# A change to a kernel

A Trainium2 kernel in raw Bass. Each change is traced through the code before it is run; then its result is given, and at the end why.

## The inputs

The reference program's inputs, by name, type and shape:

~~~text
L0_attn_x: float32 [1, 2048, 128]
L0_attn_Wq: float32 [128, 128]
L0_attn_Wk: float32 [128, 128]
L0_attn_Wv: float32 [128, 128]
L0_attn_Wo: float32 [128, 128]
L0_attn_gamma: float32 [128]
L0_attn_beta: float32 [128]
L0_ffn_ln1_w: float32 [128]
L0_ffn_ln2_w: float32 [128]
L0_ffn_Wq: float32 [128, 128]
L0_ffn_bq: float32 [128]
L0_ffn_Wk: float32 [128, 32]
L0_ffn_bk: float32 [32]
L0_ffn_Wv: float32 [128, 32]
L0_ffn_bv: float32 [32]
L0_ffn_qn_w: float32 [8]
L0_ffn_kn_w: float32 [8]
L0_ffn_Wg: float32 [8, 8]
L0_ffn_bg: float32 [8]
L0_ffn_Wo: float32 [128, 128]
L0_ffn_bo: float32 [128]
L0_ffn_Wr: float32 [128, 8]
L0_ffn_br: float32 [8]
L0_ffn_W1: float32 [8, 128, 512]
L0_ffn_b1: float32 [8, 512]
L0_ffn_W2: float32 [8, 256, 128]
L0_ffn_b2: float32 [8, 128]
~~~

## The kernel

This version passes the check below. Parts that the changes do not touch are left out, as marked.

~~~python
import numpy as np
from contextlib import ExitStack
import concourse.bass as bass
from concourse import mybir
F32 = mybir.dt.float32
BF16 = mybir.dt.bfloat16
ALU = mybir.AluOpType
ACT = mybir.ActivationFunctionType
AX = mybir.AxisListType.X
P = 128
S = 2048
T = S // P
NH, HD = 16, 8
NKV = 4
HG = 4
NA = NH // HG
NG = 2 * NA
CH = 512
NC = S // CH
BPC = CH // P
NE, HID = 8, 256
SCALE = float(HD) ** -0.5
PARTS = 3
STACK = PARTS * PARTS * HD
SHIFT = 96
NEG = -1.0e30
BOUND = 80.0
ORDER = list(range(NC))[::-1]
STEPS = [(c, kb) for c in ORDER for kb in range(BPC * (c + 1))]
NS = len(STEPS)
TILES = 2 * NS
RING = 8
LAG = 2
ITEMS = [(qb, kc) for qb in range(BPC, T)[::-1] for kc in range(1, qb // BPC + 1)[::-1]]
ITEMS += [(qb, 0) for qb in range(BPC, T)[::-1]]
LATE_ITEMS = len(ITEMS)
FIRST_NEEDED = next(i for i, (qb, kc) in enumerate(ITEMS) if kc == 0)
ITEMS += [(qb, 0) for qb in range(BPC)]
UNITS = len(ITEMS) * HG
DIAG = 2 * T
EARLY = NS - BPC - 1
SLOT_GROUP = [0, 1, NA, 2, NA + 1, 3, NA + 2, NA + 3]
FFN_BESIDE = "ffn"
PAIRS = NG // 2 - 1
HEAD = 4
LAST_MAX = NS - 6
SHIFT_PARTS, SHIFT_TURN = LAST_MAX + 1, LAST_MAX + 3
def place(i, side):
    return i + (NA - 1) * (1 - side)
def step_width(s):
    c, kb = STEPS[s]
    return CH - max(0, kb - BPC * c) * P
def item_width(i):
    qb, kc = ITEMS[i]
    return (qb % BPC + 1) * P if kc == qb // BPC else CH
def spread(steps):
    total, work = sum(step_width(s) for s in steps), HG * sum(map(item_width, range(len(ITEMS))))
    out, u, done, own = [], 0, 0, 0
    for n, s in enumerate(steps):
        own += step_width(s)
        mine = []
        while u < UNITS and (n == len(steps) - 1 or done * total < own * work):
            mine.append((u // HG, u % HG))
            done += item_width(u // HG)
            u += 1
        out.append(mine)
    return out
PAIR_STEPS = [s for s in range(HEAD, NS)] + [s for s in range(LAST_MAX + 1)]
PAIR_SPREAD = spread(PAIR_STEPS)
SPREAD = {"first": [[]] * HEAD + PAIR_SPREAD[:NS - HEAD],
# ... lines 71 to 73 left out
def maxima_of(peeled, side):
    return ("whole", "none")[side] if peeled else ("first", "second")[side]
def units_at(kind, s):
    u = SPREAD[kind][s] if s < NS else []
    a = (len(u) + 3) // 4
    b = a + (len(u) + 2) // 4
    return u[:a], u[a:b], u[b:]
def takes_shift(peeled, side):
    return side == (0 if peeled else 1)
def stream(i, peeled, stage):
    for s in range(HEAD, NS):
        stage(i, 0, s, peeled)
    for s in range(NS):
        stage(i, 1, s, peeled)
    for s in range(HEAD):
        if not peeled:
            stage(i, 2, s, peeled)
    for s in range(NS, NS + LAG + 1):
        if peeled:
            stage(i, 1, s, peeled)
def behind(side, s, d):
    return (side, s - d) if s >= d else (side - 1, s - d + NS)
def chunk_end(c):
    return max(s for s in range(NS) if STEPS[s][0] == c)
def ending(s):
    return next((c for c in ORDER if chunk_end(c) == s), None)
def turn_use(i, side, c, peeled):
    k = ORDER.index(c)
    later = takes_shift(peeled, side) and chunk_end(c) + LAG + 1 > SHIFT_TURN
    return (2 * NC + 1) * i + (NC + (1 if peeled else 0)) * side + k + (1 if later else 0)
def shift_use(i, peeled):
    before = sum(1 for c in ORDER if chunk_end(c) + LAG + 1 <= SHIFT_TURN)
    return (2 * NC + 1) * i + (0 if peeled else NC) + before
USES = NC * NG + NA
def diag_index(s):
    return sum(1 for c, kb in STEPS[:s] if kb >= BPC * c)
R_B1, R_GAMMA, R_BETA, R_LN1, R_LN2, R_BG, R_QN, R_KN = 0, 32, 33, 34, 35, 36, 37, 38
NROWS = 39
U_W, U_X, U_A, U_P, U_F = 0, 2, 6, 14, 30
NSRC = 16
SLOTS = 4
F_O, F_G, F_W, F_H, F_R, F_T, F_END = 0, 4, 8, 12, 16, 17, 21
FFN_STEP = {F_O: 4, F_G: 8, F_W: 12, F_H: 22, F_R: 27, F_T: 31}
NORM_STEP = 16
B_L, B_S, B_END = 0, 4, 8
EX0, PV0 = 2, RING // 2
NLOAD = 2 * PARTS
def source_use(n):
    return U_A + n if n < NSRC // 2 else U_F + n - NSRC // 2
def reads(u):
    return u + 1 if u < U_X else u + 1 - NC
def ffn_bank(step):
    for first, at in FFN_STEP.items():
        n = 1 if first == F_R else NC
        if at <= step < at + n:
            return first, step - at
    return None, None
def downs(k):
    return k + 1 + k // (2 * NE)
def build(nc, x, aWq, aWk, aWv, aWo, gamma, beta, ln1, ln2, Wq, bq, Wk, bk, Wv, bv, qn, kn, Wg, bg,
          Wo, bo, Wr, br, W1, b1, W2, b2, rope_cos, rope_sin, out):
    with ExitStack() as ctx:
        def sb(name, shape, dt=F32):
            return ctx.enter_context(nc.sbuf_tensor(name, shape, dt))
        def sem(name):
            return ctx.enter_context(nc.semaphore(name))
        XN = sb("XN", [P, T, P])
        MB = sb("MB", [P, 2, HG, S], BF16)
        QA = sb("QA", [P, 2, HG, S], BF16)
        KA = sb("KA", [P, 2, HG, S], BF16)
        PR = sb("PR", [P, RING, 2, CH])
        VX = sb("VX", [P, NG, T, HG * HD])
        VA = sb("VA", [P, 2, T, HG, 32])
        AO = sb("AO", [P, NG, T, HG * HD])
        WT = sb("WT", [P, 4, P])
        WN = sb("WN", [P, P + 192])
        WQKV = sb("WQKV", [P, 192])
        WO1 = sb("WO1", [P, P])
        WRS = sb("WRS", [P, NE])
        WG = sb("WG", [P, P])
        B2S = sb("B2S", [NE, P])
        ROWS = sb("ROWS", [R_QN, P])
        COLS = sb("COLS", [P, NROWS])
        QKVB = sb("QKVB", [P, 192])
        BOB = sb("BOB", [P, P])
        BRB = sb("BRB", [P, NE])
        QKN = sb("QKN", [P, 2, HD])
        COS = sb("COS", [P, T, HD // 2])
        SIN = sb("SIN", [P, T, HD // 2])
        ID = sb("ID", [P, P])
        IDB = sb("IDB", [P, P], BF16)
        CM = sb("CM", [P, P], BF16)
        SEL = sb("SEL", [NE, NE, P], BF16)
        RANK = sb("RANK", [P, NE])
        QKM = sb("QKM", [P, 2])
        KNS = sb("KNS", [P, 1])
        MHALF = sb("MHALF", [P, T])
        NBG = sb("NBG", [P, 1])
        QNX = sb("QNX", [1, 2, P])
        BN = sb("BN", [P, T, 6])
        MV = sb("MV", [P, T, 2])
        ST = sb("ST", [P, 8, T])
        MP = sb("MP", [P, HG * T, NC])
        NM = sb("NM", [P, HG * T])
        NMR = sb("NMR", [P, 2, HG * T], BF16)
        MROW = sb("MROW", [2 * HG * T, P], BF16)
        OT = sb("OT", [P, 2, CH])
        RL = sb("RL", [P, 2, BPC, HG])
        MX = sb("MX", [P, 2, T])
# ... lines 183 to 185 left out
        XT = mbf[:, 6144:8192]
        XTF = mbf[:, 0:S]
        SP3 = mbf[:, 4096:4096 + SLOTS * PARTS * CH // 2].bitcast(BF16)\
            .rearrange("p (a i n) -> p a i n", a=SLOTS, i=PARTS)
        RES = OT
        prf = PR[:, :, :, :].rearrange("p a b c -> p (a b c)")
        SELF = prf[0:NE, 0:NE * P].rearrange("p (e n) -> p e n", e=NE)
        WIN = prf[:, 1024:1536].rearrange("p (a n) -> p a n", a=4)
        QF = prf[:, 0:4096].rearrange("p (a t n) -> p a t n", a=2, t=T)
        RT = prf[:, 5120:5120 + 2560].rearrange("p (t h d) -> p t h d", t=T, h=NH + NKV)
        RTMP = prf[:, 2560:2560 + 2560].rearrange("p (a t h d) -> p a t h d", a=2, t=T, h=NH + NKV)
        SQF = prf[:, 0:2560].rearrange("p (t h d) -> p t h d", t=T, h=NH + NKV)
        aof = AO[:, :, :, :].rearrange("p g t n -> p (g t n)")
        QKV1 = aof[:, 0:T * 192].rearrange("p (t n) -> p t n", t=T)
        HS = aof[:, T * 192:T * 192 + 3 * T * (NH + NKV)].rearrange("p (a n) -> p a n", a=3)
        def quarters(stack, b):
            f = stack[:, b, :, :].rearrange("p h s -> p (h s)").bitcast(F32)
            return f[:, 0:S], f[:, S:2 * S]
        def by_tile(f):
            return f.rearrange("p (t n) -> p t n", t=T)
        OG, O1T = quarters(QA, 0)
        O2N, GT = by_tile(OG), OG
        X2, H2 = map(by_tile, quarters(KA, 0))
        GE = VA[:, 0, :, :, :].rearrange("p t h n -> p (t h n)")
        LG = O1T[:, 0:4 * T * NE].rearrange("p (a t e) -> p a t e", a=4, t=T)
        OHT = GE[0:NE, :]
        OHB = OG[0:NE, 0:S // 2].bitcast(BF16)
        SO_, YT = quarters(QA, 1)
        LNO_, LNT = quarters(KA, 1)
        SO, LNO = by_tile(SO_), by_tile(LNO_)
        XR = LNO
        PS = ctx.enter_context(nc.psum_tensor("PS", [P, 8, CH], F32))
        TB = PS[:, 7, :]
        TBH = PS[:, 7, :].bitcast(BF16)
        def parts_tensor(name, tokens):
            return nc.dram_tensor(name, [PARTS, NG, HD, HG, tokens], BF16, kind="Internal").ap()
        QP = {"first": parts_tensor("q_first", CH), "late": parts_tensor("q_late", S - CH)}
        KP = {"first": parts_tensor("k_first", CH), "late": parts_tensor("k_late", S - CH)}
        SH = nc.dram_tensor("shift_rows", [NG, 2, HG, T, P], BF16, kind="Internal").ap()
# ... lines 225 to 270 left out
        s_oe = sem("outputs_read")
        s_t = sem("transposes_ready")
        s_tr = sem("transposes_read")
        s_ch = sem("maxima_reduced")
        s_rl = sem("denominators_inverted")
        s_wgz = sem("gate_weight_zeroed")
        s_h2 = sem("ffn_tile_normed")
        s_nm = sem("shift_parts_ready")
        s_ff = sem("ffn_bank_filled")
        s_fu = sem("ffn_bank_read")
        s_ms = sem("ffn_mean_squares_ready")
        s_rs = sem("ffn_scales_ready")
        s_ng = sem("gate_bias_negated")
        s_bt = sem("back_bank_filled")
        s_br = sem("back_bank_read")
        s_ln = sem("ln_operand_ready")
        s_sig = sem("gate_sigmoid_ready")
        s_oh = sem("onehot_ready")
        s_u = sem("expert_up_ready")
        s_us = sem("expert_sigmoid_ready")
        s_ua = sem("expert_act_ready")
        s_mb = sem("expert_mask_ready")
        s_dn = sem("expert_down_done")
        s_yt = sem("y_copied")
        s_yn = sem("y_turned")
# ... lines 296 to 299 left out
        def bcast_rows(v, n):
            return v.rearrange("(a n) -> a n", a=1).broadcast_to([P, n])
        def o_first(t):
            return AO[:, NA:NG, t, :]
        def row(v):
            return v.rearrange("(a n) -> a n", a=1)
# ... lines 306 to 320 left out
        def rope(table):
            return table[:, :, :].unsqueeze(2).broadcast_to([P, T, NH + NKV, h2])
        block = ctx.enter_context(nc.Block())
        @block.sync
        def _(sp):
            xv = x[0].rearrange("(t p) n -> p t n", p=P)
            for c in range(4):
                sp.dma_start(XN[:, 4 * c:4 * c + 4, :], xv[:, 4 * c:4 * c + 4, :]).then_inc(s_x[c], 16)
            sp.wait_ge(s_w, 16 * len(first_weights))
            for dst, src in rope_weights:
                sp.dma_start(dst, src).then_inc(s_rw, 16)
# ... lines 332 to 348 left out
            def load(q, k, g, piece, landed):
                r, at = PARTS * HD, slice(0, CH) if piece == "first" else slice(CH, S)
                for j in range(PARTS):
                    sp.dma_start(q[r * j:r * (j + 1), :, at],
                                 QP[piece][:, g].rearrange("i d h s -> i d (h s)")).then_inc(landed, 16)
                    sp.dma_start(k[r * j:r * (j + 1), :, at],
                                 KP[piece][j, g].rearrange("d h s -> d (h s)").unsqueeze(0)
                                 .broadcast_to([PARTS, HD, HG * (at.stop - at.start)])).then_inc(landed, 16)
            def load_late(j):
                load(QA[:, j % 2], KA[:, j % 2], SLOT_GROUP[j], "late", s_late[j % 2])
            def load_first(j):
                load(QA[:, j % 2], KA[:, j % 2], SLOT_GROUP[j], "first", s_ld[j % 2])
                if SLOT_GROUP[j] < NA:
                    load_shift(j)
            def load_shift(j):
                sp.dma_start(QA[SHIFT:SHIFT + 2, j % 2, :, :],
                             SH[SLOT_GROUP[j]].rearrange("i h t s -> i h (t s)")).then_inc(s_ld[j % 2], 16)
            def load_max(m, piece, landed):
                load(MB[:, 0], MB[:, 1], NA + m, piece, landed)
# ... lines 368 to 375 left out
            for j in range(NG):
# ... lines 377 to 394 left out
                if j == 2 * PAIRS:
                    sp.wait_ge(s_mm, UNITS * NA)
                    sp.dma_start(W1S, W1.rearrange("e d f -> d e f")).then_inc(s_moe, 16)
                    sp.dma_start(W2S, W2.rearrange("e (m p) d -> p e m d", p=P)).then_inc(s_moe, 16)
            sp.wait_ge(s_bt, B_L + NC)
            sp.dma_start(XR[:, :, :], xv).then_inc(s_xr, 16)
            ov = out[0].rearrange("(t p) n -> p t n", p=P)
            for c in range(NC):
                sp.wait_ge(s_o, c + 1)
                sp.dma_start(ov[:, 4 * c:4 * c + 4, :], H2[:, 4 * c:4 * c + 4, :]).then_inc(s_out, 16)
            sp.wait_ge(s_out, 16 * NC)
        @block.gpsimd
        def _(gp):
            n = [0]
            def link(ins):
                n[0] += 1
                ins.then_inc(s_g, 1)
                gp.wait_ge(s_g, n[0])
# ... lines 413 to 430 left out
            link(gp.memset(KA[SHIFT:SHIFT + 2, :, :, :].rearrange("p a h s -> p (a h s)"), 1.0))
            gp.sem_inc(s_zero, 1)
            link(gp.memset(VA[:, :, :, :, :].rearrange("p a t h n -> p (a t h) n"), 0.0))
            link(gp.memset(VA[:, :, :, :, HD:HD + 1].rearrange("p a t h n -> p (a t h) n"), 1.0))
            gp.wait_ge(s_fr, reads(U_F - 1))
            qk = QKV1[:, :, 0:160].rearrange("p t (h d) -> p t h d", d=HD)
            r2, tmp = RT[:, :, :, h2:HD], RTMP[:, 1, :, :, :]
            gp.wait_ge(s_rw, 16 * len(rope_weights))
            link(gp.tensor_tensor(r2, qk[:, :, :, 0:h2], rope(SIN), ALU.mult))
            link(gp.tensor_tensor(tmp, qk[:, :, :, h2:HD], rope(COS), ALU.mult))
            gp.tensor_tensor(r2, r2, tmp, ALU.add).then_inc(s_r2, 1)
            gp.wait_ge(s_qf, 1)
            for g in range(NKV):
                gp.tensor_copy(QF[:, 1, :, g * HG * HD:(g + 1) * HG * HD].rearrange("p t (d h) -> p t d h", h=HG),
                               RT[:, :, NH + g, :].unsqueeze(3).broadcast_to([P, T, HD, HG])).then_inc(s_kf, 1)
            for g in range(NKV):
                v = QKV1[:, :, 160 + g * HD:160 + (g + 1) * HD]
                gp.tensor_copy(VX[:, (g + NA - 1) % NA, :, :].rearrange("p t (h d) -> p t h d", h=HG),
                               v.unsqueeze(2).broadcast_to([P, T, HG, HD])).then_inc(s_vx, 1)
            def build_values(at, b):
                gp.tensor_copy(VA[:, b, :, :, 0:HD],
                               VX[:, bass.ds(at, 1), :, :].rearrange("p o t (h d) -> p (o t) h d", h=HG))\
                  .then_inc(s_va, 1)
            gp.wait_ge(s_vx, NKV)
            build_values(place(0, 0), 0)
            build_values(place(0, 1), 1)
            gp.wait_ge(s_xt, NC)
            gp.wait_ge(s_wl, 16 * (len(later_weights) + NH))
            for t in range(T):
                gp.tensor_tensor(XN[:, t, :], XN[:, t, :], BOB[:, :], ALU.add).then_inc(s_kf, 1)
            gp.wait_ge(s_vc, T)
            def slot(i, side, following):
                g = 2 * i + side
                for s, (c, kb) in enumerate(STEPS):
                    if following is FFN_BESIDE and s == NORM_STEP:
                        gp.wait_ge(s_ms, 1)
                        gp.tensor_tensor(ST[:, 7, :], ST[:, 6, :], MHALF[:, :], ALU.pow).then_inc(s_rs, 1)
                    if kb < BPC * c:
                        continue
                    for p in range(2):
                        tile = 2 * s + p
                        gp.wait_ge(s_ex, EX0 + TILES * g + tile + 1)
                        v = PR[:, tile % RING, :, 0:P]
                        gp.sem_inc(s_seen, 1)
                        gp.affine_select(out=v, in_=v, compare_op=ALU.is_ge, fill=0.0, base=0,
                                         pattern=[[0, 2], [1, P]], channel_multiplier=-1).then_inc(s_mk, 1)
                if isinstance(following, int) or following is not FFN_BESIDE and following is not None:
                    gp.wait_ge(s_pv, PV0 + NS * (g + 1))
                    build_values(following, side)
            with gp.Fori(0, PAIRS - 1) as i:
                slot(i, 0, place(i + 1, 0))
                slot(i, 1, place(i + 1, 1))
            slot(PAIRS - 1, 0, NG - 2)
            slot(PAIRS - 1, 1, NG - 1)
            slot(PAIRS, 0, None)
            gp.wait_ge(s_pv, PV0 + NS * (NG - 1))
            gp.wait_ge(s_tr, 1 + turn_use(PAIRS, 0, ORDER[0], True))
            gp.tensor_copy(O2N[:, :, 0:HG * HD], AO[:, NA - 1, :, :]).then_inc(s_o2, 1)
            gp.tensor_copy(O2N[:, :, HG * HD:P].rearrange("p t (g n) -> p t g n", g=NA - 1),
                           AO[:, 0:NA - 1, :, :].rearrange("p g t n -> p t g n")).then_inc(s_o2, 1)
            slot(PAIRS, 1, FFN_BESIDE)
        @block.scalar
        def _(act):
            for dst, src in first_weights:
                act.dma_start(dst, src).then_inc(s_w, 16)
            act.sem_inc(s_ex, EX0)
            act.wait_ge(s_var, 1)
            act.activation(ST[:, 1, :], ST[:, 0, :], ACT.Sqrt).then_inc(s_std, 1)
            act.wait_ge(s_w, 16 * len(first_weights))
            for a in range(2):
                act.activation(QNX[0:1, a, :].rearrange("p (g d h) -> p g d h", g=NA, d=HD),
                               QKN[0:1, a, :].unsqueeze(1).unsqueeze(3).broadcast_to([1, NA, HD, HG]),
                               ACT.Copy).then_inc(s_qx, 1)
            act.wait_ge(s_var, 2)
            act.activation(ST[:, 3, :], ST[:, 2, :], ACT.Sqrt).then_inc(s_std, 1)
            for c in range(NC):
                act.wait_ge(s_ft, U_X + c + 1)
                act.activation(XTF[:, c * CH:(c + 1) * CH], PS[:, (U_X + c) % 8, :], ACT.Copy).then_inc(s_xt, 1)
            def factor(n):
                return (1.0, SCALE, COLS[:, R_QN:R_QN + 1], KNS[:, 0:1])[n // 4]
            def first_part(n):
                act.wait_ge(s_ft, source_use(n) + 1)
                if n >= SLOTS:
                    act.wait_ge(s_wr[n % SLOTS], 16 * (n // SLOTS))
                act.activation(SP3[:, n % SLOTS, 0, :], PS[:, source_use(n) % 8, :], ACT.Copy, scale=factor(n))\
                   .then_inc(s_hi, 1)
            def second_part(n):
                act.wait_ge(s_res, n + 1)
                act.activation(SP3[:, n % SLOTS, 1, :], RES[:, n % 2, :], ACT.Copy).then_inc(s_mid, 1)
            def split(sources):
                for n in sources:
                    first_part(n)
                    if n > sources[0]:
                        second_part(n - 1)
                second_part(sources[-1])
# ... lines 526 to 536 left out
            act.activation(HS[:, 1, :], HS[:, 0, :], ACT.Sqrt).then_inc(s_std, 1)
            split(range(NSRC // 2, NSRC))
            def slot(g, with_gate):
                for s, (c, kb) in enumerate(STEPS):
                    q0 = max(0, kb - BPC * c) * P
                    for p in range(2):
                        tile = 2 * s + p
                        if p == 0:
                            act.wait_ge(s_pv, NS * g + s + 1)
                        act.wait_ge(s_sc, TILES * g + tile + 1)
                        act.activation(PR[:, tile % RING, :, 0:CH - q0],
                                       PS[:, 2 * p:2 * p + 2, 0:CH - q0], ACT.Exp).then_inc(s_ex, 1)
                    first, k = ffn_bank(s - 1)
                    if with_gate and first == F_G:
                        act.wait_ge(s_ng, 1)
                        act.wait_ge(s_ff, F_G + k + 1)
                        act.activation(GE[:, k * CH:(k + 1) * CH], PS[:, 4 + (F_G + k) % 2, :], ACT.Exp,
                                       bias=NBG[:, 0:1], scale=-1.0).then_inc(s_sig, 1)
            with act.Fori(0, PAIRS) as i:
                slot(2 * i, False)
                slot(2 * i + 1, False)
            slot(2 * PAIRS, False)
            slot(2 * PAIRS + 1, True)
            act.wait_ge(s_var, 4)
            act.activation(ST[:, 5, :], ST[:, 4, :], ACT.Sqrt).then_inc(s_std, 1)
            act.wait_ge(s_br, B_END)
            for c in range(NC):
                for e in range(NE):
                    for m in range(2):
# ... lines 566 to 571 left out
                act.wait_ge(s_f, c + 1)
                act.activation(H2[:, 4 * c:4 * c + 4, :], X2[:, 4 * c:4 * c + 4, :], ACT.Sigmoid).then_inc(s_fs, 1)
        @block.tensor
        def _(pe):
            def front(u):
                if U_X <= u - 8 < U_A:
                    pe.wait_ge(s_xt, u - 8 - U_X + 1)
                elif u >= 8:
                    pe.wait_ge(s_fr, reads(u - 8))
                return PS[:, u % 8, :]
            pe.wait_ge(s_id, 1)
            pe.wait_ge(s_w, 16 * len(first_weights))
            bank = front(U_W)
            for k in range(4):
# ... lines 586 to 634 left out
            def shift_turn(i, peeled):
                pe.wait_ge(s_nm, i + 1)
                pe.wait_ge(s_tr, shift_use(i, peeled) + 1)
                pe.transpose(TBH[:, 0:P], NMR[:, :, :].rearrange("p a n -> p (a n)"), IDB[:, :]).then_inc(s_t, 1)
            def scores(i, side, s, p):
                c, kb = STEPS[s]
                g, b = 2 * i + side, side % 2
                q0 = max(0, kb - BPC * c) * P
                pe.wait_ge(s_ex, TILES * g + 2 * s + p + 1)
                for k in range(2):
                    last = pe.matmul(PS[:, 2 * p + k, 0:CH - q0],
                                     KA[:, b, 2 * p + k, kb * P:(kb + 1) * P],
                                     QA[:, b, 2 * p + k, c * CH + q0:(c + 1) * CH], start=True, stop=True)
                last.then_inc(s_sc, 1)
            def values(i, side, s):
                c, kb = STEPS[s]
                g, b = 2 * i + side, side % 2
                q0 = max(0, kb - BPC * c) * P
                if kb == 0:
                    pe.wait_ge(s_oe, NC * g + ORDER.index(c) + 1)
                if kb >= BPC * c:
                    pe.wait_ge(s_mk, DIAG * g + 2 * diag_index(s + 1))
                pe.wait_ge(s_ex, EX0 + TILES * g + 2 * s + 2)
                for hh in range(HG):
                    last = pe.matmul(PS[32 * hh:32 * hh + 32, 6, q0:CH], VA[:, b, kb, hh, :],
                                     PR[:, (2 * s + hh // 2) % RING, hh % 2, 0:CH - q0],
                                     start=kb == 0, stop=kb == BPC * (c + 1) - 1)
                last.then_inc(s_pv, 1)
            def turn(i, side, c, peeled):
                g = 2 * i + side
                pe.wait_ge(s_oe, NC * g + ORDER.index(c) + 2)
                pe.wait_ge(s_tr, turn_use(i, side, c, peeled) + 1)
                for k in range(BPC):
                    last = pe.transpose(TB[:, k * P:(k + 1) * P], OT[:, c % 2, k * P:(k + 1) * P], ID[:, :])
                last.then_inc(s_t, 1)
            def stage(i, side, s, peeled):
                if s == 0:
                    pe.wait_ge(s_late[side % 2], 16 * NLOAD * (i + 1 + side // 2))
                    pe.wait_ge(s_ld[side % 2], 16 * (NLOAD + 1) * (i + 1 + side // 2))
                    pe.wait_ge(s_va, 2 * i + side + 1)
                parts = units_at(maxima_of(peeled, side), s) if side < 2 else ((), (), ())
                for p in range(2):
                    if s < NS:
# ... lines 678 to 680 left out
                side_v, v = behind(side, s, LAG)
                if v < NS and side_v >= 0:
                    values(i, side_v, v)
                side_t, t = behind(side, s, LAG + 1)
                if ending(t) is not None and side_t >= 0:
                    turn(i, side_t, ending(t), peeled)
                for item, hh in parts[2]:
                    max_unit(i, item, hh)
                if s == SHIFT_TURN and takes_shift(peeled, side):
                    shift_turn(i, peeled)
                if peeled and side == 1:
                    ffn(s)
            def ffn(s):
                first, k = ffn_bank(s)
                if first is None:
                    return
                use = first + k
                bank = PS[:, 4 + use % 2, :]
                if use == 0:
                    pe.wait_ge(s_mr, 2 + UNITS * NA)
                    pe.wait_ge(s_o2, 2)
                if use >= 2:
                    pe.wait_ge(s_fu, use - 1)
                if first == F_O:
                    for j in range(BPC):
                        last = pe.transpose(bank[:, j * P:(j + 1) * P], O2N[:, 4 * k + j, :], ID[:, :])
                if first == F_G:
                    pe.wait_ge(s_fu, F_O + k + 1)
                    pe.wait_ge(s_wl, 16 * (len(later_weights) + NH))
                    last = pe.matmul(bank, WG[:, :], O1T[:, k * CH:(k + 1) * CH], start=True, stop=True)
                if first == F_W:
                    pe.wait_ge(s_fu, F_G + k + 1)
                    for j in range(BPC):
                        t = 4 * k + j
                        last = pe.matmul(bank[:, j * P:(j + 1) * P], GT[:, t * P:(t + 1) * P], WO1[:, :],
                                         start=True, stop=True)
                if first == F_H:
                    pe.wait_ge(s_h2, 4 * (k + 1))
                    for j in range(BPC):
                        last = pe.transpose(bank[:, j * P:(j + 1) * P], H2[:, 4 * k + j, :], ID[:, :])
                if first == F_R:
                    pe.wait_ge(s_fu, F_R)
                    for t in range(T):
                        last = pe.matmul(bank[:, t * NE:(t + 1) * NE], XT[:, t * P:(t + 1) * P], WRS[:, :],
                                         start=True, stop=True)
                if first == F_T:
                    pe.wait_ge(s_oh, 1)
                    for j in range(BPC):
                        last = pe.transpose(bank[0:NE, j * P:(j + 1) * P], LG[:, 3, 4 * k + j, :], ID[:, :])
                last.then_inc(s_ff, 1)
            for s in range(HEAD):
                stage(0, 0, s, False)
            with pe.Fori(0, PAIRS) as i:
                stream(i, False, stage)
            stream(PAIRS, True, stage)
            def back(u):
                if u >= 8:
                    pe.wait_ge(s_br, u - 7)
                return PS[:, u % 8, :]
            pe.wait_ge(s_tr, 1 + USES)
            pe.wait_ge(s_ln, T)
            for c in range(NC):
                bank = back(B_L + c)
                for k in range(BPC):
                    last = pe.transpose(bank[:, k * P:(k + 1) * P], LNO[:, 4 * c + k, :], ID[:, :])
                last.then_inc(s_bt, 1)
            for c in range(NC):
                pe.wait_ge(s_br, B_L + c + 1)
                bank = back(B_S + c)
# ... lines 750 to 754 left out
            pe.wait_ge(s_br, B_END)
            pe.wait_ge(s_fu, F_END)
            pe.wait_ge(s_moe, 32)
            units = [(c, e, m) for c in range(NC) for e in range(NE) for m in range(2)]
            def up(k):
                c, e, m = units[k]
# ... lines 761 to 771 left out
            def down(k):
                c, e, m = units[k]
                pe.wait_ge(s_ua, 2 * (k + 1))
                if e == 0 and m == 0 and c >= 1:
                    pe.wait_ge(s_yt, c)
                last = pe.matmul(PS[:, 6, :], W2S[:, e, m, :], PR[:, 4 + k % 2, 0, :],
                                 start=e == 0 and m == 0, stop=False)
                last.then_inc(s_dn, 1)
                if e == NE - 1 and m == 1:
                    pe.matmul(PS[:, 6, :], B2S[:, :], OHT[:, c * CH:(c + 1) * CH], start=False, stop=True)\
                      .then_inc(s_dn, 1)
# ... lines 783 to 797 left out
        def _(dve):
            n = [0]
            def link(ins):
                n[0] += 1
                ins.then_inc(s_v, 1)
                dve.wait_ge(s_v, n[0])
# ... lines 804 to 808 left out
            dve.sem_inc(s_tr, 1)
            def moments(src, landed=None):
                for t in range(T):
                    if landed and t % BPC == 0:
                        dve.wait_ge(landed[t // BPC], 16)
                    last = dve.bn_stats(BN[:, t, :], src(t))
                link(last)
                for t in range(T):
                    last = dve.bn_aggr(MV[:, t, :], BN[:, t, :])
                link(last)
            moments(lambda t: XN[:, t, :], s_x)
            dve.tensor_scalar(ST[:, 0, :], MV[:, :, 1], 1e-5, None, ALU.add).then_inc(s_var, 1)
            dve.wait_ge(s_std, 1)
            link(dve.reciprocal(ST[:, 1, :], ST[:, 1, :]))
            for t in range(T):
                dve.tensor_scalar(XN[:, t, :], XN[:, t, :], MV[:, t, 0:1], ST[:, 1, t:t + 1],
                                  ALU.subtract, ALU.mult).then_inc(s_xn, 1)
            link(dve.tensor_tensor(ST[:, 2, :], ST[:, 1, :], ST[:, 1, :], ALU.mult))
            link(dve.tensor_tensor(ST[:, 2, :], ST[:, 2, :], MV[:, :, 1], ALU.mult))
            dve.tensor_scalar(ST[:, 2, :], ST[:, 2, :], 1e-6, None, ALU.add).then_inc(s_var, 1)
            dve.wait_ge(s_std, 2)
            link(dve.reciprocal(ST[:, 3, :], ST[:, 3, :]))
# ... lines 831 to 838 left out
            dve.tensor_copy(WN[:, 0:P], WT[:, 2, :])
            dve.tensor_scalar(NBG[:, :], COLS[:, R_BG:R_BG + 1], -1.0, None, ALU.mult).then_inc(s_ng, 1)
            dve.tensor_scalar(KNS[:, :], COLS[:, R_KN:R_KN + 1], SCALE, None, ALU.mult)
            dve.tensor_scalar(WN[:, P:P + 192], WQKV[:, :], COLS[:, R_LN1:R_LN1 + 1], None, ALU.mult)\
# ... lines 843 to 853 left out
            def factor(n):
                return (1.0, SCALE, COLS[:, R_QN:R_QN + 1], KNS[:, 0:1])[n // 4]
            def remainder(n):
                if n >= 2:
                    dve.wait_ge(s_lo, n - 1)
                dve.wait_ge(s_hi, n + 1)
                dve.scalar_tensor_tensor(RES[:, n % 2, :], PS[:, source_use(n) % 8, :], factor(n),
                                         SP3[:, n % SLOTS, 0, :], ALU.mult, ALU.subtract).then_inc(s_res, 1)
            def third_part(n):
                dve.wait_ge(s_mid, n + 1)
                dve.tensor_tensor(SP3[:, n % SLOTS, 2, :], RES[:, n % 2, :], SP3[:, n % SLOTS, 1, :], ALU.subtract)\
                   .then_inc(s_lo, 1)
            def split(sources):
                for n in sources:
                    remainder(n)
                    if n > sources[0]:
                        third_part(n - 1)
                    dve.wait_ge(s_res, n + 1)
                    dve.sem_inc(s_fr, 1)
                third_part(sources[-1])
            split(range(NSRC // 2))
            dve.wait_ge(s_rw, 16 * len(rope_weights))
            for t in range(T):
                dve.wait_ge(s_vc, t + 1)
                dve.scalar_tensor_tensor(QKV1[:, t, :], PS[:, (U_P + t) % 8, P:P + 192], ST[:, 3, t:t + 1],
                                         QKVB[:, :], ALU.mult, ALU.add).then_inc(s_fr, 1)
            dve.wait_ge(s_fr, reads(U_F - 1))
            qk = QKV1[:, :, 0:160].rearrange("p t (h d) -> p t h d", d=HD)
# ... lines 882 to 886 left out
            link(dve.tensor_reduce(hs, SQF[:, :, :, :], AX, ALU.add))
            dve.tensor_scalar(HS[:, 0, :], HS[:, 0, :], 1.0 / HD, 1e-6, ALU.mult, ALU.add).then_inc(s_var, 1)
            link(dve.tensor_tensor(r1, r1, tmp, ALU.subtract))
            dve.wait_ge(s_std, 3)
# ... lines 891 to 893 left out
            dve.tensor_tensor(RT[:, :, NH:NH + NKV, :], RT[:, :, NH:NH + NKV, :], rr[:, :, NH:NH + NKV, :],
                              ALU.mult).then_inc(s_qf, 1)
            for g in range(NA):
                gh = slice(g * HG, (g + 1) * HG)
                dve.tensor_tensor(QF[:, 0, :, g * HG * HD:(g + 1) * HG * HD].rearrange("p t (d h) -> p t h d", h=HG),
                                  RT[:, :, gh, :], rr[:, :, gh, :], ALU.mult).then_inc(s_qf, 1)
            split(range(NSRC // 2, NSRC))
            def max_unit(i, item, hh):
                qb, kc = ITEMS[item]
                u = item * HG + hh
                w = item_width(item)
                dve.wait_ge(s_mm, UNITS * i + u + 1)
                dve.reduce_max(MP[:, hh * T + qb, kc:kc + 1], PS[:, 4 + u % 2, 0:w], AX).then_inc(s_mr, 1)
            def shift_parts(i):
                dve.wait_ge(s_mr, 2 + UNITS * (i + 1))
                dve.tensor_reduce(NM[:, :], MP[:, :, :], AX, ALU.max, negate=True).then_inc(s_ch, 1)
                dve.wait_ge(s_ch, 2 * i + 1)
                dve.tensor_copy(NMR[:, 0, :], NM[:, :]).then_inc(s_ch, 1)
                dve.wait_ge(s_ch, 2 * i + 2)
                dve.tensor_tensor(NMR[:, 1, :], NM[:, :], NMR[:, 0, :], ALU.subtract).then_inc(s_nm, 1)
            def shift_read(i, peeled):
                dve.wait_ge(s_t, shift_use(i, peeled) + 1)
                dve.wait_ge(s_shw, 16 * (NA + i))
                dve.tensor_copy(MROW[:, :], TBH[:, 0:P]).then_inc(s_tr, 1)
            def copy_out(i, side, c):
                dve.wait_ge(s_pv, PV0 + NS * (2 * i + side) + chunk_end(c) + 1)
                dve.tensor_copy(OT[:, c % 2, :], PS[:, 6, :]).then_inc(s_oe, 1)
            def normalise(i, side, c, peeled):
                dve.wait_ge(s_t, turn_use(i, side, c, peeled) + 1)
                o = TB.rearrange("p (k h n) -> p k h n", k=BPC, h=HG)
                dve.reciprocal(RL[:, c % 2, :, :], o[:, :, :, HD]).then_inc(s_rl, 1)
                dve.wait_ge(s_rl, NC * (2 * i + side) + ORDER.index(c) + 1)
                at = NA + i if peeled and side else place(i, side)
                dve.tensor_tensor(
                    AO[:, bass.ds(at, 1), 4 * c:4 * c + 4, :].rearrange("p o t (h d) -> p (o t) h d", h=HG),
                    o[:, :, :, 0:HD], RL[:, c % 2, :, :].unsqueeze(3).broadcast_to([P, BPC, HG, HD]),
                    ALU.mult).then_inc(s_tr, 1)
            def stage(i, side, s, peeled):
                parts = units_at(maxima_of(peeled, side), s) if side < 2 else ((), (), ())
                for item, hh in (*parts[0], *parts[1]):
                    max_unit(i, item, hh)
                side_v, v = behind(side, s, LAG)
                if ending(v) is not None and side_v >= 0:
                    copy_out(i, side_v, ending(v))
                side_t, t = behind(side, s, LAG + 1)
                if ending(t) is not None and side_t >= 0:
                    normalise(i, side_t, ending(t), peeled)
                for item, hh in parts[2]:
                    max_unit(i, item, hh)
                if s == SHIFT_PARTS and takes_shift(peeled, side):
                    shift_parts(i)
                if s == SHIFT_TURN and takes_shift(peeled, side):
                    shift_read(i, peeled)
                if peeled and side == 1:
                    ffn(s)
            def ffn(s):
                first, k = ffn_bank(s)
                at = slice(k * CH, (k + 1) * CH) if first is not None else None
                bank = PS[:, 4 + (first + k) % 2, :] if first is not None else None
                if first == F_O:
                    dve.wait_ge(s_ff, F_O + k + 1)
                    dve.tensor_copy(O1T[:, at], bank).then_inc(s_fu, 1)
                g, n = ffn_bank(s - 1)
                if g == F_G:
                    ge = GE[:, n * CH:(n + 1) * CH]
                    dve.wait_ge(s_sig, n + 1)
                    link(dve.tensor_scalar(ge, ge, 1.0, None, ALU.add))
                    link(dve.reciprocal(ge, ge))
                    dve.tensor_tensor(GT[:, n * CH:(n + 1) * CH], O1T[:, n * CH:(n + 1) * CH], ge, ALU.mult)\
                       .then_inc(s_fu, 1)
                if first == F_W:
                    dve.wait_ge(s_ff, F_W + k + 1)
                    dve.wait_ge(s_kf, NKV + T)
                    dve.tensor_tensor(X2[:, 4 * k:4 * k + 4, :].rearrange("p t n -> p (t n)"), bank,
                                      XN[:, 4 * k:4 * k + 4, :].rearrange("p t n -> p (t n)"), ALU.add)\
                       .then_inc(s_fu, 1)
                if s == NORM_STEP:
                    dve.wait_ge(s_fu, F_H)
                    link(dve.tensor_tensor(H2[:, :, :], X2[:, :, :], X2[:, :, :], ALU.mult))
                    link(dve.tensor_reduce(ST[:, 6, :], H2[:, :, :], AX, ALU.add))
                    dve.tensor_scalar(ST[:, 6, :], ST[:, 6, :], 1.0 / P, 1e-6, ALU.mult, ALU.add).then_inc(s_ms, 1)
                    dve.wait_ge(s_rs, 1)
                    for t in range(T):
                        dve.tensor_scalar(H2[:, t, :], X2[:, t, :], ST[:, 7, t:t + 1], None, ALU.mult)\
                           .then_inc(s_h2, 1)
                if first == F_H:
                    dve.wait_ge(s_ff, F_H + k + 1)
                    dve.tensor_scalar(XT[:, at], bank, COLS[:, R_LN2:R_LN2 + 1], None, ALU.mult).then_inc(s_fu, 1)
                if first == F_R:
                    dve.wait_ge(s_ff, F_R + 1)
                    lg = LG[:, 0, :, :]
                    brb = BRB[:, :].unsqueeze(1).broadcast_to([P, T, NE])
                    rank = RANK[:, :].unsqueeze(1).broadcast_to([P, T, NE])
                    dve.tensor_tensor(lg, bank[:, 0:T * NE].rearrange("p (t e) -> p t e", t=T), brb, ALU.add)\
                       .then_inc(s_fu, 1)
                    dve.wait_ge(s_fu, F_R + 1)
                    link(dve.tensor_reduce(MX[:, 0, :], lg, AX, ALU.max))
                    mx = MX[:, 0, :].unsqueeze(2).broadcast_to([P, T, NE])
                    link(dve.tensor_tensor(LG[:, 1, :, :], lg, mx, ALU.is_equal))
                    link(dve.tensor_tensor(LG[:, 2, :, :], LG[:, 1, :, :], rank, ALU.mult))
                    link(dve.tensor_reduce(MX[:, 1, :], LG[:, 2, :, :], AX, ALU.max))
                    mx1 = MX[:, 1, :].unsqueeze(2).broadcast_to([P, T, NE])
                    dve.tensor_tensor(LG[:, 3, :, :], LG[:, 2, :, :], mx1, ALU.is_equal).then_inc(s_oh, 1)
                if first == F_T:
                    dve.wait_ge(s_ff, F_T + k + 1)
                    dve.tensor_copy(OHT[:, at], bank[0:NE, :])
                    dve.tensor_copy(OHB[:, at], bank[0:NE, :]).then_inc(s_fu, 1)
            for s in range(HEAD):
                stage(0, 0, s, False)
            with dve.Fori(0, PAIRS) as i:
                stream(i, False, stage)
            stream(PAIRS, True, stage)
            dve.wait_ge(s_tr, 1 + USES)
            dve.wait_ge(s_pv, PV0 + NS * NG)
            moments(o_first)
            dve.tensor_scalar(ST[:, 4, :], MV[:, :, 1], 1e-5, None, ALU.add).then_inc(s_var, 1)
            dve.wait_ge(s_std, 4)
            link(dve.reciprocal(ST[:, 5, :], ST[:, 5, :]))
            for t in range(T):
                dve.tensor_scalar(LNO[:, t, :].rearrange("p (g n) -> p g n", g=4), o_first(t), MV[:, t, 0:1],
                                  ST[:, 5, t:t + 1], ALU.subtract, ALU.mult).then_inc(s_ln, 1)
            for c in range(NC):
                dve.wait_ge(s_bt, B_L + c + 1)
                dve.tensor_scalar(LNT[:, c * CH:(c + 1) * CH], PS[:, (B_L + c) % 8, :],
                                  COLS[:, R_GAMMA:R_GAMMA + 1], COLS[:, R_BETA:R_BETA + 1],
                                  ALU.mult, ALU.add).then_inc(s_br, 1)
            for c in range(NC):
                dve.wait_ge(s_bt, B_S + c + 1)
                dve.tensor_copy(SO[:, 4 * c:4 * c + 4, :].rearrange("p t n -> p (t n)"), PS[:, (B_S + c) % 8, :])\
                   .then_inc(s_br, 1)
            for c in range(NC):
                for e in range(NE):
                    for m in range(2):
# ... lines 1027 to 1029 left out
                        dve.scalar_tensor_tensor(PR[:, 2 + k % 2, 0, :], PS[:, 2 * (k % 2), :],
                                                 COLS[:, R_B1 + 4 * e + m:R_B1 + 4 * e + m + 1], PR[:, k % 2, 0, :],
                                                 ALU.add, ALU.mult).then_inc(s_ua, 1)
                        dve.wait_ge(s_ua, 2 * k + 1)
                        dve.wait_ge(s_mb, k // 2 + 1)
                        if k >= 2:
                            dve.wait_ge(s_dn, downs(k - 2))
                        dve.tensor_tensor(PR[:, 4 + k % 2, 0, :], PR[:, 2 + k % 2, 0, :], PS[:, 4 + (k // 2) % 2, :],
                                          ALU.mult).then_inc(s_ua, 1)
                dve.wait_ge(s_dn, (2 * NE + 1) * (c + 1))
                dve.tensor_copy(YT[:, c * CH:(c + 1) * CH], PS[:, 6, :]).then_inc(s_yt, 1)
                dve.wait_ge(s_yn, c + 1)
                x2 = X2[:, 4 * c:4 * c + 4, :].rearrange("p t n -> p (t n)")
                dve.tensor_tensor(x2, x2, PS[:, 7, :], ALU.add).then_inc(s_f, 1)
                dve.wait_ge(s_fs, c + 1)
                so = SO[:, 4 * c:4 * c + 4, :].rearrange("p t n -> p (t n)")
# ... lines 1046 to 1051 left out
_INS = ['L0_attn_x', 'L0_attn_Wq', 'L0_attn_Wk', 'L0_attn_Wv', 'L0_attn_Wo', 'L0_attn_gamma', 'L0_attn_beta',
# ... lines 1053 to 1055 left out
def rope_tables():
    inv = (np.float32(1.0) / np.float32(10000.0) ** (np.arange(0, HD, 2, dtype=np.float32) / np.float32(HD)))
    f = np.arange(S, dtype=np.float32)[:, None] * inv.astype(np.float32)[None, :]
    return np.cos(f).astype(np.float32), np.sin(f).astype(np.float32)
def kernel(**inputs):
# ... lines 1061 to 1066 left out
    for name, a in named:
        arrays[f"in_{name}"] = a
        args.append(nc.dram_tensor(f"in_{name}", a.shape, mybir.dt.from_np(a.dtype), kind="ExternalInput").ap())
    out = nc.dram_tensor("out_0", (1, S, P), F32, kind="ExternalOutput").ap()
# ... lines 1071 to 1074 left out
~~~

## The check

Each version is built for the chip and then run in the instruction-level simulator with its race detector on. The run must end, and the outputs must be finite and agree with the reference within bounds. A version can fail by a data race, a semaphore race, a deadlock, NaN or inf, wrong values, a read of memory that it has not written, or a refusal by the build. The simulator fills memory that was never written with NaN and refuses most reads of bytes that still belong to an earlier tile.

## Change 1, to the kernel above

~~~diff
--- before.py
+++ after.py
@@ -112,9 +112,12 @@
 U_W, U_X, U_A, U_P, U_F = 0, 2, 6, 14, 30
 NSRC = 16
 SLOTS = 4
-F_O, F_G, F_W, F_H, F_R, F_T, F_END = 0, 4, 8, 12, 16, 17, 21
-FFN_STEP = {F_O: 4, F_G: 8, F_W: 12, F_H: 22, F_R: 27, F_T: 31}
-NORM_STEP = 16
+FFN_AT = {4: ("O", 0), 5: ("O", 1), 6: ("G", 0), 7: ("O", 2), 9: ("G", 1), 10: ("O", 3), 12: ("W", 0),
+          13: ("G", 2), 15: ("W", 1), 17: ("G", 3), 19: ("W", 2), 21: ("W", 3), 24: ("H", 0), 25: ("H", 1),
+          26: ("H", 2), 27: ("H", 3), 28: ("R", 0), 30: ("T", 0), 31: ("T", 1), 32: ("T", 2), 33: ("T", 3)}
+FFN_USE = {work: n for n, work in enumerate(FFN_AT.values())}
+F_END = len(FFN_USE)
+SCALE_STEP = 22
 B_L, B_S, B_END = 0, 4, 8
 EX0, PV0 = 2, RING // 2
 NLOAD = 2 * PARTS
@@ -122,12 +125,6 @@
     return U_A + n if n < NSRC // 2 else U_F + n - NSRC // 2
 def reads(u):
     return u + 1 if u < U_X else u + 1 - NC
-def ffn_bank(step):
-    for first, at in FFN_STEP.items():
-        n = 1 if first == F_R else NC
-        if at <= step < at + n:
-            return first, step - at
-    return None, None
 def downs(k):
     return k + 1 + k // (2 * NE)
 def build(nc, x, aWq, aWk, aWv, aWo, gamma, beta, ln1, ln2, Wq, bq, Wk, bk, Wv, bv, qn, kn, Wg, bg,
@@ -280,6 +277,7 @@
         s_fu = sem("ffn_bank_read")
         s_ms = sem("ffn_mean_squares_ready")
         s_rs = sem("ffn_scales_ready")
+        s_gt = sem("gated_output_ready")
         s_ng = sem("gate_bias_negated")
         s_bt = sem("back_bank_filled")
         s_br = sem("back_bank_read")
@@ -462,7 +460,7 @@
             def slot(i, side, following):
                 g = 2 * i + side
                 for s, (c, kb) in enumerate(STEPS):
-                    if following is FFN_BESIDE and s == NORM_STEP:
+                    if following is FFN_BESIDE and s == SCALE_STEP:
                         gp.wait_ge(s_ms, 1)
                         gp.tensor_tensor(ST[:, 7, :], ST[:, 6, :], MHALF[:, :], ALU.pow).then_inc(s_rs, 1)
                     if kb < BPC * c:
@@ -546,11 +544,12 @@
                         act.wait_ge(s_sc, TILES * g + tile + 1)
                         act.activation(PR[:, tile % RING, :, 0:CH - q0],
                                        PS[:, 2 * p:2 * p + 2, 0:CH - q0], ACT.Exp).then_inc(s_ex, 1)
-                    first, k = ffn_bank(s - 1)
-                    if with_gate and first == F_G:
+                    work, k = FFN_AT.get(s - 1, (None, None))
+                    if with_gate and work == "G":
+                        use = FFN_USE[work, k]
                         act.wait_ge(s_ng, 1)
-                        act.wait_ge(s_ff, F_G + k + 1)
-                        act.activation(GE[:, k * CH:(k + 1) * CH], PS[:, 4 + (F_G + k) % 2, :], ACT.Exp,
+                        act.wait_ge(s_ff, use + 1)
+                        act.activation(GE[:, k * CH:(k + 1) * CH], PS[:, 4 + use % 2, :], ACT.Exp,
                                        bias=NBG[:, 0:1], scale=-1.0).then_inc(s_sig, 1)
             with act.Fori(0, PAIRS) as i:
                 slot(2 * i, False)
@@ -691,39 +690,39 @@
                 if peeled and side == 1:
                     ffn(s)
             def ffn(s):
-                first, k = ffn_bank(s)
-                if first is None:
+                if s not in FFN_AT:
                     return
-                use = first + k
+                work, k = FFN_AT[s]
+                use = FFN_USE[work, k]
                 bank = PS[:, 4 + use % 2, :]
                 if use == 0:
                     pe.wait_ge(s_mr, 2 + UNITS * NA)
                     pe.wait_ge(s_o2, 2)
                 if use >= 2:
                     pe.wait_ge(s_fu, use - 1)
-                if first == F_O:
+                if work == "O":
                     for j in range(BPC):
                         last = pe.transpose(bank[:, j * P:(j + 1) * P], O2N[:, 4 * k + j, :], ID[:, :])
-                if first == F_G:
-                    pe.wait_ge(s_fu, F_O + k + 1)
+                if work == "G":
+                    pe.wait_ge(s_fu, FFN_USE["O", k] + 1)
                     pe.wait_ge(s_wl, 16 * (len(later_weights) + NH))
                     last = pe.matmul(bank, WG[:, :], O1T[:, k * CH:(k + 1) * CH], start=True, stop=True)
-                if first == F_W:
-                    pe.wait_ge(s_fu, F_G + k + 1)
+                if work == "W":
+                    pe.wait_ge(s_gt, k + 1)
                     for j in range(BPC):
                         t = 4 * k + j
                         last = pe.matmul(bank[:, j * P:(j + 1) * P], GT[:, t * P:(t + 1) * P], WO1[:, :],
                                          start=True, stop=True)
-                if first == F_H:
+                if work == "H":
                     pe.wait_ge(s_h2, 4 * (k + 1))
                     for j in range(BPC):
                         last = pe.transpose(bank[:, j * P:(j + 1) * P], H2[:, 4 * k + j, :], ID[:, :])
-                if first == F_R:
-                    pe.wait_ge(s_fu, F_R)
+                if work == "R":
+                    pe.wait_ge(s_fu, FFN_USE["H", NC - 1] + 1)
                     for t in range(T):
                         last = pe.matmul(bank[:, t * NE:(t + 1) * NE], XT[:, t * P:(t + 1) * P], WRS[:, :],
                                          start=True, stop=True)
-                if first == F_T:
+                if work == "T":
                     pe.wait_ge(s_oh, 1)
                     for j in range(BPC):
                         last = pe.transpose(bank[0:NE, j * P:(j + 1) * P], LG[:, 3, 4 * k + j, :], ID[:, :])
@@ -947,46 +946,45 @@
                 if peeled and side == 1:
                     ffn(s)
             def ffn(s):
-                first, k = ffn_bank(s)
-                at = slice(k * CH, (k + 1) * CH) if first is not None else None
-                bank = PS[:, 4 + (first + k) % 2, :] if first is not None else None
-                if first == F_O:
-                    dve.wait_ge(s_ff, F_O + k + 1)
-                    dve.tensor_copy(O1T[:, at], bank).then_inc(s_fu, 1)
-                g, n = ffn_bank(s - 1)
-                if g == F_G:
+                work, k = FFN_AT.get(s, (None, 0))
+                use = FFN_USE.get((work, k), 0)
+                at, tiles, bank = slice(k * CH, (k + 1) * CH), slice(BPC * k, BPC * (k + 1)), PS[:, 4 + use % 2, :]
+                gate, n = FFN_AT.get(s - 1, (None, 0))
+                if gate == "G":
                     ge = GE[:, n * CH:(n + 1) * CH]
                     dve.wait_ge(s_sig, n + 1)
-                    link(dve.tensor_scalar(ge, ge, 1.0, None, ALU.add))
+                    dve.tensor_scalar(ge, ge, 1.0, None, ALU.add).then_inc(s_fu, 1)
+                if work not in (None, "G"):
+                    dve.wait_ge(s_ff, use + 1)
+                if work == "O":
+                    dve.tensor_copy(O1T[:, at], bank).then_inc(s_fu, 1)
+                if gate == "G":
+                    dve.wait_ge(s_fu, FFN_USE["G", n] + 1)
                     link(dve.reciprocal(ge, ge))
                     dve.tensor_tensor(GT[:, n * CH:(n + 1) * CH], O1T[:, n * CH:(n + 1) * CH], ge, ALU.mult)\
-                       .then_inc(s_fu, 1)
-                if first == F_W:
-                    dve.wait_ge(s_ff, F_W + k + 1)
+                       .then_inc(s_gt, 1)
+                if work == "W":
                     dve.wait_ge(s_kf, NKV + T)
-                    dve.tensor_tensor(X2[:, 4 * k:4 * k + 4, :].rearrange("p t n -> p (t n)"), bank,
-                                      XN[:, 4 * k:4 * k + 4, :].rearrange("p t n -> p (t n)"), ALU.add)\
-                       .then_inc(s_fu, 1)
-                if s == NORM_STEP:
-                    dve.wait_ge(s_fu, F_H)
-                    link(dve.tensor_tensor(H2[:, :, :], X2[:, :, :], X2[:, :, :], ALU.mult))
-                    link(dve.tensor_reduce(ST[:, 6, :], H2[:, :, :], AX, ALU.add))
+                    dve.tensor_tensor(X2[:, tiles, :].rearrange("p t n -> p (t n)"), bank,
+                                      XN[:, tiles, :].rearrange("p t n -> p (t n)"), ALU.add).then_inc(s_fu, 1)
+                    dve.wait_ge(s_fu, use + 1)
+                    link(dve.tensor_tensor(H2[:, tiles, :], X2[:, tiles, :], X2[:, tiles, :], ALU.mult))
+                    link(dve.tensor_reduce(ST[:, 6, tiles], H2[:, tiles, :], AX, ALU.add))
+                if s == SCALE_STEP:
                     dve.tensor_scalar(ST[:, 6, :], ST[:, 6, :], 1.0 / P, 1e-6, ALU.mult, ALU.add).then_inc(s_ms, 1)
                     dve.wait_ge(s_rs, 1)
                     for t in range(T):
                         dve.tensor_scalar(H2[:, t, :], X2[:, t, :], ST[:, 7, t:t + 1], None, ALU.mult)\
                            .then_inc(s_h2, 1)
-                if first == F_H:
-                    dve.wait_ge(s_ff, F_H + k + 1)
+                if work == "H":
                     dve.tensor_scalar(XT[:, at], bank, COLS[:, R_LN2:R_LN2 + 1], None, ALU.mult).then_inc(s_fu, 1)
-                if first == F_R:
-                    dve.wait_ge(s_ff, F_R + 1)
+                if work == "R":
                     lg = LG[:, 0, :, :]
                     brb = BRB[:, :].unsqueeze(1).broadcast_to([P, T, NE])
                     rank = RANK[:, :].unsqueeze(1).broadcast_to([P, T, NE])
                     dve.tensor_tensor(lg, bank[:, 0:T * NE].rearrange("p (t e) -> p t e", t=T), brb, ALU.add)\
                        .then_inc(s_fu, 1)
-                    dve.wait_ge(s_fu, F_R + 1)
+                    dve.wait_ge(s_fu, use + 1)
                     link(dve.tensor_reduce(MX[:, 0, :], lg, AX, ALU.max))
                     mx = MX[:, 0, :].unsqueeze(2).broadcast_to([P, T, NE])
                     link(dve.tensor_tensor(LG[:, 1, :, :], lg, mx, ALU.is_equal))
@@ -994,8 +992,7 @@
                     link(dve.tensor_reduce(MX[:, 1, :], LG[:, 2, :, :], AX, ALU.max))
                     mx1 = MX[:, 1, :].unsqueeze(2).broadcast_to([P, T, NE])
                     dve.tensor_tensor(LG[:, 3, :, :], LG[:, 2, :, :], mx1, ALU.is_equal).then_inc(s_oh, 1)
-                if first == F_T:
-                    dve.wait_ge(s_ff, F_T + k + 1)
+                if work == "T":
                     dve.tensor_copy(OHT[:, at], bank[0:NE, :])
                     dve.tensor_copy(OHB[:, at], bank[0:NE, :]).then_inc(s_fu, 1)
             for s in range(HEAD):
~~~

### Trace

1. The diff, hunk by hunk.
 - Constants: `F_O`..`F_T`, `FFN_STEP`, `NORM_STEP` go; `FFN_AT`, `FFN_USE`, `SCALE_STEP = 22` come; `F_END = len(FFN_USE)`.
 - `ffn_bank` is removed.
 - New semaphore `s_gt`.
 - Pool: the `ALU.pow` over `ST[:, 6, :]` moves from step 16 to step 22.
 - Scalar: the gate `Exp` takes its bank and its `s_ff` count from `FFN_USE`.
 - Tensor `ffn`: the work order changes; W waits on `s_gt`, R on `FFN_USE["H", NC - 1] + 1`.
 - Vector `ffn`: the gate's `s_fu` increment moves to the `+ 1.0`; a work may run between that and the reciprocal; squares and sums go per chunk after W; H, R and T take their waits from one line.

2. Uses by insertion order: O0=0, O1=1, G0=2, O2=3, G1=4, O3=5, W0=6, G2=7, W1=8, G3=9, W2=10, W3=11, H0..H3=12..15, R=16, T0..T3=17..20. `F_END` is 21. Every work in {O, G, W, H, R, T} increments `s_ff` once at `last.then_inc(s_ff, 1)`, in this order.

3. Does Vector increment `s_fu` in the same order, with a G handled one step late?
 - Step 7: G0 (`gate == "G"`, n=0) increments before O2's copy: 3, then 4.
 - Step 10: G1 makes 5, O3 makes 6. Step 12: W0 makes 7. Step 14: G2 makes 8. Step 15: W1 makes 9. Step 18: G3 makes 10. Steps 19 and 21: 11 and 12.
 - H makes 13..16, R 17, T 18..21.
 
 Count equals use+1 everywhere. The Trainium skill's PSUM page calls the VectorE queue strict FIFO. All increments come from this one engine, so no foreign increment can fill a count.

4. Bank reuse. `pe.wait_ge(s_fu, use - 1)` means use-2 has been read, the last holder of bank `4 + use % 2`.
 - G0 (use 2, bank 4) waits for 1: O0 copied.
 - G1 (use 4, bank 4) waits for 3, G0's increment. That bank is read by Scalar, not Vector. Does 3 prove Scalar finished? The `tensor_scalar` carrying it follows `dve.wait_ge(s_sig, n + 1)`, and `s_sig` sits on the `Exp` that read the bank. It does.
 - W3 (use 11, bank 5) waits for 10, that is G3 (use 9).
 - T3 (use 20, bank 4) waits for 19, past T1.
 
 While Scalar reads G0 in bank 4, Tensor may write O2 in bank 5. They differ. Use 0 still waits `s_mr >= 2 + UNITS * NA`; the body of `max_unit` on Tensor is left out, but these waits retain all reads of the maxima.

5. Gate chain at step 7 by hand. Scalar at s=7 finds `FFN_AT[6] = ("G", 0)`, waits `s_ff >= 3`, reads bank 4 and increments `s_sig`. Vector waits `s_sig >= 1`, adds 1.0 into `ge`, waits `s_ff >= 4`, copies O2 from bank 5, then waits `s_fu >= 3`. The in-place add needs a completion wait before `reciprocal` reads it; `dve.wait_ge(s_fu, FFN_USE["G", n] + 1)` is that wait, since its third increment is the add's own. The reciprocal is linked before the multiply. O2's copy fills `O1T` columns 1024..1535 and the multiply reads 0..511, so the interposed copy is disjoint.

6. `GT` and `O2N` are both `OG`. Writing GT chunk n destroys tiles 4n..4n+3. Could a transpose still need them? O n reads exactly those tiles, and `G n` waits `s_fu >= FFN_USE["O", n] + 1`, which follows `s_ff` of O n. At step 7 GT0 overwrites columns 0..511 while O2 reads 1024..1535 and O3 later 1536..2047. Disjoint chunks.

7. W k waits `s_gt >= k + 1`; the counter is incremented on the GT multiply only, at Vector steps 7, 10, 14, 18. W0..W3 run at Tensor steps 12, 15, 19, 21, each later. `s_gt` starts at zero and has one writer engine.

8. Can the tighter order close a cycle?
 - Step 10: Vector waits `s_sig >= 2`. Scalar gives it after step 10's exponentials, needing Tensor's step 10 scores, issued at the head of stage 10 ahead of `ffn(10)`. The following `s_ff >= 6` needs `ffn(10)`, which asks `s_fu >= 4`, reached at step 7.
 - Step 17: G3 asks `s_fu >= 8`, G2 at Vector step 14. That needs Scalar step 14 and `ffn(13)`, all behind stage 17.
 - Chunk 3 ends at step 15, so the copy is at stage 17 and the turn at 18. Vector's step 17 has only the copy-out of work before the turn. At 18 `normalise` precedes the G3 wait; Tensor's turn at 18 needs that copy, and the step 18 scores precede it.
 - Step 24: H0 waits `s_h2 >= 4`, produced at Vector step 22.
 
 Lines 678 to 680 of `stage` are left out; the placement of scores before values rests on the printed remainder.

9. Pool at step 22. Diagonal steps of the first two chunks are 12..15 and 24..27. The pow now waits `s_ms` after masks 12..15 and before 24. Vector's `s_ms` at step 22 needs W3 at step 21, none of which needs masks 24 on. Values of step 24 run at Tensor stage 26, so a Pool waiting until then delays but cannot lock. `s_rs` returns to Vector at step 22.

10. Norm pieces. W0 on Vector: X2 add makes `s_fu` 7, waits `use + 1 = 7`, squares tiles 0..3 into H2, links, reduces `[P,4,128]` to `ST[:, 6, 0:4]`, links. W1..W3 fill 4..7, 8..11, 12..15. All sixteen columns exist before the step 22 `tensor_scalar`, whose result Pool awaits. The scaled H2 writes follow linked reduces.

11. H2 is now first written at step 12 instead of 16. It is the second half of `KA[:, 0]`, last read by group 6 scores. Does that read end first? W0's `s_ff` comes from Tensor after group 6 on the same queue; the TensorE page states that matmuls complete in program order. X2, the other half, is written at this same point. The printed loads into slot 0 end with group 6.

12. Remaining aliases. `GE` is `VA[:, 0]`: group 6's values end at stage 1 of side 1, G0 is at 6, and Scalar writes only after `s_ff >= 3`. `LG` overlays `O1T` columns 0..511 at step 28, past G3's matmul and GT3. `OHT` over `GE` and `OHB` over `OG` come at step 30, past W3. R waits `s_fu >= 16`, all of H. T waits `s_oh`. No operand changes engine or memory kind.

13. Other ends: `pe.wait_ge(s_fu, F_END)` asks 21, which step 3 delivers. `link` counts are formed in Python and `ffn` runs only in the peeled stream, outside `Fori`. Left-out lines cannot be checked for the deleted names. One semaphore is added; the skill gives 256 per core.

14. Weighing: no fault was found. The riskiest access is Tensor's G1 write into bank 4 after Scalar's read of G0, closed by `dve.wait_ge(s_sig, n + 1)` ahead of the `s_fu` increment. The forecast is that the version will pass.

Verdict before the run: it passes the check (chance of passing: 91 in 100).

### Result

The version passed the check.

## Why change 1 passed

A near version failed with a semaphore race:

~~~text
SemaphoreRace: DVE (I-8512) increments semaphore 163:ffn_bank_read from 2 to 3 and is not ordered after PE (I-6092)'s wait for it >= 2, which can be met by DVE (I-8510) (incremented it to 2) and also by this update: on hardware the wait may pass after either.
~~~

From that version to this one:

~~~diff
--- before.py
+++ after.py
@@ -952,6 +952,7 @@
                 gate, n = FFN_AT.get(s - 1, (None, 0))
                 if gate == "G":
+                    ge = GE[:, n * CH:(n + 1) * CH]
                     dve.wait_ge(s_sig, n + 1)
-                    dve.sem_inc(s_fu, 1)
+                    dve.tensor_scalar(ge, ge, 1.0, None, ALU.add).then_inc(s_fu, 1)
                 if work not in (None, "G"):
                     dve.wait_ge(s_ff, use + 1)
@@ -959,6 +960,5 @@
                     dve.tensor_copy(O1T[:, at], bank).then_inc(s_fu, 1)
                 if gate == "G":
-                    ge = GE[:, n * CH:(n + 1) * CH]
-                    link(dve.tensor_scalar(ge, ge, 1.0, None, ALU.add))
+                    dve.wait_ge(s_fu, FFN_USE["G", n] + 1)
                     link(dve.reciprocal(ge, ge))
                     dve.tensor_tensor(GT[:, n * CH:(n + 1) * CH], O1T[:, n * CH:(n + 1) * CH], ge, ALU.mult)\
~~~

The weakest place is the Vector increment of `s_fu` that follows the O1 copy. `FFN_USE` gives O1 use 1 and O2 use 3, both in bank 5, so Tensor's O2 waits `s_fu >= 2`, meaning O1 has been copied. The next increment, for G0, must not arrive before that copy ends. The wait on `s_sig` does not order it: G0 needs only `FFN_USE["O", 0] + 1`, the copy of O0.

In the passing version the increment rides on `dve.tensor_scalar(ge, ge, 1.0, None, ALU.add).then_inc(s_fu, 1)`, behind the copy on the strict FIFO VectorE queue. The near version issued a bare `dve.sem_inc(s_fu, 1)` there. The message says DVE I-8512 (2 to 3) is not ordered after PE I-6092's wait for 2, which I-8510 can also meet; that wait is likely O2's `use - 1`.

The rule is on the PSUM page: engine-attached updates fire on completion, while semaphore operations on the sequencer wait only for dispatch. Overwriting bank 5 during O1's copy could follow on a chip (not run). The moved add is itself awaited by `FFN_USE["G", n] + 1` before the reciprocal.

The trace in hindsight. The forecast was right. Step 3 came nearest: it recounts the `s_fu` order and cites VectorE's FIFO, which is half the reason. It did not say that the increment must be ordered after the copy's own increment or after Tensor's wait, as it is here by being attached to a compute instruction; "no foreign increment can fill a count" leaves out an early increment by Vector itself, which is what the near version met. Steps 4 and 5 saw that the increment sits on the add, but used it for Scalar's bank read and the reciprocal. Steps 4, 8 and 11 leaned partly on left-out lines (`max_unit`, `stage`, the load loop); the result settles their doubts for this simulator check only.

To carry over. When a change moves a bank-release increment earlier on VectorE, check that it is attached to a compute instruction queued behind the earlier bank read, or that it follows a wait for that read's completion or an explicit drain, because a bare semaphore increment does not by itself wait for that read to complete.
